# A change to a kernel

A Trainium2 kernel in raw Bass. Each change is traced through the code before it is run; then its result is given, and at the end why.

## The inputs

From the reference program:

~~~python
kernel_name = 'mk_gps_d1_gnn_r8_82fce6'
~~~

The reference program's inputs, by name, type and shape:

~~~text
x: float32 [6250, 256]
src: int32 [106250]
dst: int32 [106250]
edge_attr_16: float32 [106250, 16]
L0_gnn_W1: float32 [256, 256]
L0_gnn_att_src1: float32 [8, 32]
L0_gnn_att_dst1: float32 [8, 32]
L0_gnn_W_e1: float32 [16, 256]
L0_gnn_att_e1: float32 [8, 32]
L0_gnn_b1: float32 [256]
L0_gnn_W2: float32 [256, 256]
L0_gnn_att_src2: float32 [8, 32]
L0_gnn_att_dst2: float32 [8, 32]
L0_gnn_W_e2: float32 [16, 256]
L0_gnn_att_e2: float32 [8, 32]
L0_gnn_b2: float32 [256]
L0_mix_W_qkv: float32 [256, 768]
L0_mix_b_qkv: float32 [768]
L0_mix_W_out: float32 [256, 256]
L0_mix_b_out: float32 [256]
L0_ffn_router_w1: float32 [256, 128]
L0_ffn_router_b1: float32 [128]
L0_ffn_router_w2: float32 [128, 6]
L0_ffn_router_b2: float32 [6]
L0_ffn_expert_w1: float32 [6, 256, 256]
L0_ffn_expert_b1: float32 [6, 256]
L0_ffn_expert_w2: float32 [6, 256, 256]
L0_ffn_expert_b2: float32 [6, 256]
L0_ffn_expert_w3: float32 [6, 256, 256]
L0_ffn_expert_b3: float32 [6, 256]
~~~

## The kernel

This version passes the check below. Parts that the changes do not touch are left out, as marked.

~~~python
from contextlib import ExitStack
import numpy as np
import concourse.bass as bass
from concourse import mybir
F32 = mybir.dt.float32
BF16 = mybir.dt.bfloat16
I32 = mybir.dt.int32
U32 = mybir.dt.uint32
ALU = mybir.AluOpType
ACT = mybir.ActivationFunctionType
AX = mybir.AxisListType
P = 128
N = 6250
# ... lines 14 to 19 left out
NB = 50
NP = NB * P
GT = P // H
NG = -(-E // (P * GT))
# ... lines 24 to 28 left out
WIN = P + 1
BIG = 1e38
# ... lines 31 to 33 left out
CH = 2 * P
# ... lines 35 to 43 left out
def build(nc, x, src_t, dst_t, dst_g, first_row, last_row, edge_b, W1, as1, ad1, We1, ae1, b1, W2, as2, ad2, We2,
          ae2, b2, Wqkv, bqkv, Wout, bout, rw1, rb1, rw2, rb2, ew1, eb1, ew2, eb2, ew3, eb3, out):
    with ExitStack() as top:
# ... lines 47 to 57 left out
        same = sb("same", [P, NG, P + 1], BF16)
# ... lines 59 to 67 left out
        row_iota = sb("row_iota", [P, P])
# ... lines 69 to 85 left out
        slots = nc.dram_tensor("slots", (TT * P, F), F32).ap()
# ... lines 87 to 99 left out
def prepare(nc, sb, pb, sem, v):
    ident, sep, same = v["ident"], v["sep"], v["same"]
    begins, ends_sep, ends_same, fix_rows = v["begins"], v["ends_sep"], v["ends_same"], v["fix_rows"]
    src_sb, rel, islast, first_sb = v["src_sb"], v["rel"], v["islast"], v["first_sb"]
    row_iota, hsel = v["row_iota"], v["hsel"]
    wext, wedge, gbias = v["wext"], v["wedge"], v["gbias"]
    wq, bq, vw, bvw, cst = v["wq"], v["bq"], v["vw"], v["bvw"], v["cst"]
    with ExitStack() as ctx:
        def tmp(name, shape, dt=F32):
            return sb(name, shape, dt, ctx)
# ... lines 110 to 150 left out
        load(first_b[:], v["first_row"].broadcast_to((P, T)))
        load(last_b[:], v["last_row"].broadcast_to((P, T)))
# ... lines 153 to 156 left out
        for k in range(GT):
            load(dg[H * k:H * k + H], v["dst_g"][:, k, :].unsqueeze(0).broadcast_to((H, NG, P)))
        for l in range(2):
            W, a_s, a_d, W_e, a_e = ((v[f"{n}{l + 1}"]) for n in ("W", "as", "ad", "We", "ae"))
            load(wext[:, :, l, 0:F], W.rearrange("(a p) f -> p a f", p=P))
            for j, a in enumerate((a_s, a_d, a_e)):
                load(att[:, 3 * l + j, :], a.rearrange("(a h) c -> a (h c)", a=1).broadcast_to((P, F)))
# ... lines 164 to 169 left out
        load(bq[:], bqkv[:, 0:F].broadcast_to((P, F)))
        load(wv[:], Wqkv[:, 2 * F:3 * F].rearrange("(a p) f -> p a f", p=P))
        load(wo[:], v["Wout"].rearrange("(a p) f -> p a f", p=P))
        load(bo[:], v["bout"].rearrange("(a f) -> a f", a=1).broadcast_to((P, F)))
# ... lines 174 to 184 left out
        def _(pool):
            nc.gpsimd.iota(pcol[:], pattern=[[0, 1]], base=0, channel_multiplier=1).then_inc(s_iota, 1)
            nc.gpsimd.iota(irow[:], pattern=[[1, P]], base=0, channel_multiplier=0).then_inc(s_iota, 1)
            nc.gpsimd.iota(ihead[:].rearrange("p a (h c) -> p a h c", c=C), pattern=[[4, 2], [1, 4], [0, C]],
# ... lines 189 to 194 left out
            nc.gpsimd.tensor_scalar(sep[:], same[:], BIG, -BIG, ALU.mult, ALU.add).then_inc(s_sep, 1)
        @block.vector
        def _(vec):
# ... lines 198 to 202 left out
            nc.vector.tensor_copy(row_iota[:], irow[:])
# ... lines 204 to 207 left out
            nc.vector.tensor_scalar(ident[:], row_iota[:], bitsf[:, 3:4], None, ALU.is_equal)
            nc.vector.tensor_scalar(bmask[:], row_iota[:, 0:H], bitsf[:, 2:3], None, ALU.is_equal)
# ... lines 210 to 214 left out
            nc.vector.memset(same[:, :, 0:1], 0.0)
            nc.vector.memset(same[:, :, P:P + 1], 0.0)
# ... lines 217 to 221 left out
            nc.vector.tensor_tensor(same[:, :, 1:P], dg[:, :, 1:P], dg[:, :, 0:P - 1], ALU.is_equal).then_inc(s_same, 1)
            vec.drain()
            nc.vector.tensor_single_scalar(ends_sep[:], begins[:], -BIG, ALU.mult)
            nc.vector.tensor_scalar(ends_same[:], begins[:], -1.0, 1.0, ALU.mult, ALU.add)
            for l in range(2):
                for j, to in ((0, wext[:, :, l, F:F + H]), (1, wext[:, :, l, F + H:ROW])):
                    nc.vector.tensor_tensor(prod[:], wext[:, :, l, 0:F],
                                            att[:, 3 * l + j, :].unsqueeze(1).broadcast_to((P, 2, F)), ALU.mult)
# ... lines 230 to 232 left out
                nc.vector.tensor_tensor(prod[:, 0, :], we[:, l, :], att[:, 3 * l + 2, :], ALU.mult)
# ... lines 234 to 236 left out
                nc.vector.tensor_tensor(wedge[:, l], we_h[:, l, :].unsqueeze(1).broadcast_to((P, H, H)),
                                        bmask[:].unsqueeze(2).broadcast_to((P, H, H)), ALU.mult)
# ... lines 239 to 241 left out
            nc.vector.tensor_single_scalar(means[:, 0:3], means[:, 0:3], 1.0 / F, ALU.mult)
# ... lines 243 to 246 left out
            for a in range(2):
                nc.vector.tensor_scalar(bvb[:, a, :], ones[:], bv[:, a:a + 1], None, ALU.mult)
# ... lines 249 to 269 left out
def blocks(nc, sb, pb, sem, v):
# ... lines 271 to 273 left out
    with ExitStack() as ctx:
        def tmp(name, shape, dt=F32):
            return sb(name, shape, dt, ctx)
# ... lines 277 to 314 left out
        def run(eng, step):
# ... lines 316 to 323 left out
        def _(sp):
            sp.dma_start(wk[:], v["Wqkv"][:, F:2 * F].rearrange("(a p) f -> p a f", p=P)).then_inc(s["w_in"], 16)
            sp.dma_start(bk[:], v["bqkv"].rearrange("(a f) -> a f", a=1)[:, F:2 * F].broadcast_to((P, F))).then_inc(s["w_in"], 16)
# ... lines 327 to 329 left out
            def fetch(n, q):
                sp.wait_ge(s["xn"], n + 1)
                sp.dma_start(xb[:, q], x[bass.ds(n * CH, CH), :].rearrange("(b p) f -> p b f", p=P)).then_inc(s[f"x{q}"], 16)
# ... lines 333 to 337 left out
        def _(pool):
            nc.gpsimd.iota(inode[:], pattern=[[P, NB]], base=0, channel_multiplier=1).then_inc(s["mask"], 1)
            with pool.Fori(0, NCH) as n:
                pool.wait_ge(s["mv"], n + 1)
                nc.gpsimd.tensor_tensor(rstd[:], epsb[:], cst[:, 0:1].broadcast_to((P, 2)), ALU.pow).then_inc(s["rstd"], 1)
            pool.wait_ge(s["fin"], 1)
            nc.gpsimd.tensor_tensor(inv[:], norm[:], cst[:, 1:2].broadcast_to((P, 2)), ALU.pow).then_inc(s["finp"], 1)
        @block.vector
        def _(vec):
# ... lines 347 to 355 left out
            nc.vector.tensor_single_scalar(kmean[:], kmean[:], 1.0 / F, ALU.mult)
# ... lines 357 to 370 left out
            def normalise(n, u):
# ... lines 372 to 375 left out
                for b in range(2):
                    op = nc.vector.tensor_scalar(xn[:, u, b, 0:F], xb[:, q, b, :], mv[:, b, 0:1], rstd[:, b:b + 1],
                                                 ALU.subtract, ALU.mult)
                op.then_inc(s["xn"], 1)
            def centre(n):
                vec.wait_ge(s["k"], n + 1)
                nc.vector.tensor_tensor(kc[:], ps_k[:].rearrange("p (b f) -> p b f", b=2),
                                        bk[:].unsqueeze(1).broadcast_to((P, 2, F)), ALU.add).then_inc(s["kc"], 1)
            def keys(n, q):
# ... lines 385 to 387 left out
                nc.vector.reciprocal(inv[:], inv[:])
                vec.drain()
                nc.vector.tensor_tensor(inv[:], inv[:], nmask[:, bass.ds(2 * n, 2)], ALU.mult)
                vec.drain()
                vec.wait_ge(s["kx"], n + 1)
                for b in range(2):
                    nc.vector.tensor_scalar(k2r[:, q, b, :], k2[:, b, :], inv[:, b:b + 1], None, ALU.mult)
                vec.drain()
                nc.vector.tensor_tensor(k4[:, q], k2r[:, q], k2r[:, q], ALU.mult).then_inc(s["k2r"], 1)
# ... lines 397 to 406 left out
            run(vec, step)
# ... lines 408 to 415 left out
            nc.vector.reciprocal(inv[:], inv[:])
            vec.drain()
            nc.vector.tensor_single_scalar(inv[:], inv[:], float(N) ** -0.5, ALU.mult)
            vec.drain()
            for a in range(2):
                op = nc.vector.tensor_scalar(kxs[:, a, :], ps_kx[a][:, 0:F + 1], inv[:, a:a + 1], None, ALU.mult)
# ... lines 422 to 429 left out
        def _(act):
# ... lines 431 to 444 left out
            def rows(n, q, h):
# ... lines 446 to 452 left out
                act.dma_start(table[bass.ds(n * CH, CH), :].rearrange("(b p) f -> p b f", p=P), row[:, q]
# ... lines 454 to 464 left out
            run(act, step)
# ... lines 466 to 468 left out
        def _(pe):
# ... lines 470 to 475 left out
                        op = nc.tensor.transpose(turn[:, a * CH + b * P:a * CH + b * P + P], xn[:, u, b, a * P:a * P + P], ident[:])
                op.then_inc(s["turned"], 1)
            def key_products(n):
                pe.wait_ge(s["copied"], n + 1)
                if not isinstance(n, int) or n > 0:
                    pe.wait_ge(s["kc"], n)
                for b in range(2):
                    for a in range(2):
                        op = nc.tensor.matmul(ps_k[:, b * F:b * F + F], xnT[:, a, b * P:b * P + P], wk[:, a, :],
                                              start=(a == 0), stop=(a == 1))
                op.then_inc(s["k"], 1)
            def row_products(n):
                pe.wait_ge(s["rectified"], n + 1)
                if not isinstance(n, int) or n > 0:
                    pe.wait_ge(s["rowc"], n)
                for b in range(2):
                    for a in range(2):
                        op = nc.tensor.matmul(ps_row[b][:, 0:ROW], hT[:, a, b * P:b * P + P], wext[:, a, 0, :],
                                              start=(a == 0), stop=(a == 1))
                op.then_inc(s["row"], 1)
            def sums(n, u, first=False, end=False):
                pe.wait_ge(s["k2r"], n + 2)
                for b in range(2):
                    for a in range(2):
                        nc.tensor.matmul(ps_kx[a][:, 0:F + 1], k2r[:, u % 2, b, a * P:a * P + P], xn[:, u, b, :],
                                         start=first and b == 0, stop=end and b == 1, skip_group_check=True)
                        op = nc.tensor.matmul(ps_kx[a][:, F + 1:F + 2], k4[:, u % 2, b, a * P:a * P + P], ones[:], start=False,
                                              stop=end and b == 1, skip_group_check=True)
                op.then_inc(s["kx"], 1)
            def step(n, u, h, more=True):
                key_products(n)
                if not isinstance(n, int) or n > 0:
                    sums(n - 1, (u + 3) % 4, first=isinstance(n, int) and n == 1)
                if more:
                    turns(n + 1, (u + 1) % 4)
                row_products(n)
            pe.sem_inc(s["kx"], 2)
            pe.sem_inc(s["row"], 1)
            pe.wait_ge(s["setup"], 1)
            turns(0, 0)
            run(pe, step)
            sums(NCH - 1, (NCH - 1) % 4, end=True)
            pe.wait_ge(s["fin"], 2)
            pe.wait_ge(s["rowc"], NCH)
            for b in range(2):
                for a in range(2):
                    nc.tensor.transpose(ps_end[:, b * F + a * P:b * F + a * P + P], kxs[:, a, b * P:b * P + P], ident[:])
            for a in range(2):
                nc.tensor.transpose(ps_k[0:1, a * P:a * P + P], kxs[:, a, F:F + 1], ident[:])
            for b in range(2):
                op = nc.tensor.matmul(ps_row[0][0:1, 0:F], bv2[:, b:b + 1], wvo[:, b, :], start=(b == 0), stop=(b == 1))
            op.then_inc(s["fins"], 1)
            pe.wait_ge(s["fin"], 3)
            for a in range(2):
                for b in range(2):
                    nc.tensor.matmul(turn[:, a * F:a * F + F], kxT[:, b, a * P:a * P + P], vw[:, b, :],
                                     start=(b == 0), stop=False)
                op = nc.tensor.matmul(turn[:, a * F:a * F + F], ksT[:, a * P:a * P + P], bvwk[:], start=False, stop=True)
            op.then_inc(s["fins"], 1)
def edges(nc, sb, pb, sem, v):
    layer = v["layer"]
    ident, acc, sep, same, ends = v["ident"], v["acc"], v["sep"], v["same"], v["ends"]
    parts, src_sb, rel, islast = v["parts"], v["src_sb"], v["rel"], v["islast"]
    first_sb, row_iota, wedge = v["first_sb"], v["row_iota"], v["wedge"]
    table = v["table"][layer]
    with ExitStack() as ctx:
        def tmp(name, shape, dt=F32):
            return sb(f"e{layer}_{name}", shape, dt, ctx)
        idx = tmp("idx", [P, 2, GT], I32)
        rows = [tmp(f"rows{q}", [P, GT, ROW]) for q in range(2)]
        win = tmp("win", [P, 2, GT, H])
        eattr = tmp("eattr", [P, 2, 2, P])
        hot = tmp("hot", [P, 2, GT, WIN])
        hotT = tmp("hotT", [P, 4, P])
        sepg = tmp("sepg", [P, P + 1], BF16)
        al = tmp("al", [P, P])
        lr = tmp("lr", [P, P])
# ... lines 553 to 559 stand in the diff
        msg = tmp("msg", [P, 4, F])
# ... lines 561 to 566 stand in the diff
        s = {n: sem(f"e{layer}_{n}", ctx) for n in names}
        s_on = sem(f"e{layer}_on", ctx)
        ctx.callback(clear_semaphores, nc, [*s.values(), s_on])
        block = ctx.enter_context(nc.Block())
        def plain(eng):
            eng.wait_ge(s_on, 1)
        @block.sync
        def _(sp):
            first = [sp.alloc_register(f"e{layer}_sp{k}") for k in range(GT)]
            def fetch(g, q):
                sp.wait_ge(s["scores"], g + 1)
                plain(sp)
                sp.reg_load(first, first_sb[0:1, bass.ds(g * GT, GT)])
                for k in range(GT):
                    at = sp.snap(first[k], min_val=0, max_val=N)
                    sp.dma_start(win[:, q, k, :], table[bass.ds(at, P), F + H:ROW]).then_inc(s[f"win{q}"], 16)
                sp.dma_start(eattr[:, q], v["edge_b"][:, bass.ds(g * 2, 2), :]).then_inc(s[f"eattr{q}"], 16)
            with sp.Fori(0, NG // 2) as i:
                for q in range(2):
                    fetch(2 * i + q, q)
        @block.gpsimd
        def _(pool):
            pool.sem_inc(s_on, 1)
            def gather(g, q):
                pool.wait_ge(s["idx"], g + 1)
                for k in range(GT):
                    pool.wait_ge(s["msg"], 16 * g + k + 1)
                    pool.nop(nofuse=True)
                    nc.gpsimd.indirect_dma_start(
                        out=rows[q][:, k, :], out_offset=None, in_=table,
                        in_offset=bass.IndirectOffsetOnAxis(ap=idx[:, q, k:k + 1], axis=0)).then_inc(s[f"rows{q}"], 16)
            with pool.Fori(0, NG // 2) as i:
                for q in range(2):
                    gather(2 * i + q, q)
        @block.vector
        def _(vec):
            def one_hots(g, q, r):
                if not isinstance(g, int) or g > 1:
                    vec.wait_ge(s["sum"], 16 * g + 4 * r - 12)
# ... lines 606 to 612 stand in the diff
                if k == 0:
                    vec.wait_ge(s["probT"], g + 1)
                vec.wait_ge(s["sum"], 16 * g + 16 + k - 3)
                nc.vector.tensor_tensor(
                    msg[:, k % 4, :].rearrange("p (h c) -> p h c", c=C),
                    rows[q][:, k, 0:F].rearrange("p (h c) -> p h c", c=C),
                    ps_pr[q][:, H * k:H * k + H].unsqueeze(2).broadcast_to((P, H, C)), ALU.mult).then_inc(s["msg"], 1)
            def indices(g, q):
                nc.vector.tensor_copy(idx[:, q, :], src_sb[:, bass.ds(g * GT, GT)]).then_inc(s["idx"], 1)
            def leaky(g, q, i, more=True):
                vec.wait_ge(s[f"rows{q}"], 256 * i + 256)
                if more:
                    indices(g + 2, q)
                vec.wait_ge(s["scores"], g + 3)
                plain(vec)
                nc.vector.tensor_tensor(al[:].rearrange("p (k h) -> p k h", h=H),
                                        ps_al[:, 0:P].rearrange("p (k h) -> p k h", h=H), rows[q][:, :, F:F + H], ALU.add)
                vec.drain()
                nc.vector.scalar_tensor_tensor(lr[:], al[:], 0.2, al[:], ALU.mult, ALU.max).then_inc(s["leaky"], 1)
            def highest(g):
                nc.vector.tensor_copy(sepg[:], sep[:, bass.ds(g, 1), :].rearrange("p a b -> p (a b)"))
                vec.drain()
                vec.wait_ge(s["turned"], g + 1)
                nc.vector.tensor_tensor_scan(peak[:], sepg[:, 0:P], ps_al[:, P:2 * P], -BIG, ALU.add, ALU.max)
                vec.drain()
            def less_highest(g):
                nc.vector.tensor_tensor_scan(seg[:, ::-1], sepg[:, 1:P + 1][:, ::-1], peak[:, ::-1], -BIG, ALU.add, ALU.max)
                vec.drain()
                nc.vector.tensor_tensor(less[:], ps_al[:, P:2 * P], seg[:], ALU.subtract).then_inc(s["less"], 1)
# ... lines 642 to 648 stand in the diff
                nc.vector.tensor_tensor_scan(tot[:, ::-1], sepg[:, 1:P + 1][:, ::-1], run[:, ::-1], -BIG, ALU.add, ALU.max)
                vec.drain()
                nc.vector.tensor_copy(ends[:, bass.ds(g, 1), :, 1:2].rearrange("p a b c -> p (a b c)"), tot[:, 0:P:P - 1])
                nc.vector.tensor_single_scalar(run[:], tot[:], 1e-16, ALU.add)
                vec.drain()
            def inverse():
                nc.vector.reciprocal(seg[:], run[:])
                vec.drain()
# ... lines 657 to 663 stand in the diff
                    message(g, q, k)
                    if softmax and k == 1:
                        one_hots(n, p, 3)
                    if ahead and k == 5:
                        one_hots(g + 2, q, 0)
                    if softmax and k == 6:
                        leaky(n, p, i if p == 1 else i + 1, more=ahead)
                    if softmax and k == 7:
                        highest(n)
                    if softmax and k == 8:
                        less_highest(n)
                    if ahead and k == 9:
                        one_hots(g + 2, q, 1)
                    if softmax and k == 10:
                        running(n)
                    if softmax and k == 11:
                        whole(n)
                    if softmax and k == 12:
                        inverse()
                    if softmax and k == 13:
                        probability(n)
                    if ahead and k == 14:
# ... lines 686 to 691 stand in the diff
                one_hots(0, 0, r)
            for r in range(3):
                one_hots(1, 1, r)
            leaky(0, 0, 0)
            highest(0)
            less_highest(0)
            running(0)
            whole(0)
            inverse()
            probability(0)
            with vec.Fori(0, NG // 2 - 1) as i:
                step(2 * i, 0, i)
                step(2 * i + 1, 1, i)
            step(NG - 2, 0, NG // 2 - 1, ahead=False)
            step(NG - 1, 1, NG // 2 - 1, softmax=False, ahead=False)
        @block.scalar
        def _(act):
            first = [act.alloc_register(f"e{layer}_act{k}") for k in range(GT)]
            def hot_copy(g, r):
                act.wait_ge(s["hotT"], 4 * g + r + 1)
# ... lines 712 to 718 stand in the diff
                plain(act)
                nc.scalar.activation(acc[:, :, bass.ds(at[k], P)], ps_sum[k % 4][:, :, 0:P], ACT.Copy).then_inc(s["window"], 1)
                nc.scalar.activation(parts[:, bass.ds(g * GT + k, 1)].rearrange("p t a b -> p (t a) b"),
                                     ps_sum[k % 4][:, :, 0:P + 1:P], ACT.Copy).then_inc(s["taken"], 1)
            def step(g, q, softmax=True, ahead=True):
                act.reg_load(first, first_sb[0:1, bass.ds(g * GT, GT)])
                at = [act.snap(first[k], min_val=0, max_val=N) for k in range(GT)]
                for k in range(GT):
                    window(g, k, at)
                    if softmax and k == 1:
                        hot_copy(g + 1, 3)
                    if softmax and k == 8:
                        exps(g + 1)
                    if ahead and k in (5, 9, 14):
                        hot_copy(g + 2, {5: 0, 9: 1, 14: 2}[k])
            act.sem_inc(s["window"], 1)
            act.sem_inc(s["taken"], 4)
            act.sem_inc(s["ex"], 1)
            for r in range(4):
                hot_copy(0, r)
            exps(0)
            for r in range(3):
                hot_copy(1, r)
            with act.Fori(0, NG // 2 - 1) as i:
                step(2 * i, 0)
                step(2 * i + 1, 1)
            step(NG - 2, 0, ahead=False)
            step(NG - 1, 1, softmax=False, ahead=False)
        @block.tensor
        def _(pe):
            def turn_hot(g, q, r):
                pe.wait_ge(s["hot"], 4 * g + r + 1)
                for k in range(4):
                    op = nc.tensor.transpose(ps_hot[:, k * P:k * P + P], hot[:, q, 4 * r + k, 0:P], ident[:])
                op.then_inc(s["hotT"], 1)
            def scores(g, q, r, i):
                if r == 0:
                    if not isinstance(g, int) or g > 0:
                        pe.wait_ge(s["less"], g)
                    pe.wait_ge(s[f"win{q}"], 256 * i + 256)
                    pe.wait_ge(s[f"eattr{q}"], 16 * i + 16)
                    for a in range(2):
                        nc.tensor.matmul(ps_al[:, 64 * a:64 * a + 64], eattr[:, q, a, :],
                                         wedge[:, layer].rearrange("p b h -> p (b h)"), start=(a == 0), stop=False,
                                         skip_group_check=True)
                pe.wait_ge(s["hotTc"], 4 * g + r + 1)
                for k in range(4):
                    m = H * (4 * r + k)
                    op = nc.tensor.matmul(ps_al[:, m:m + H], hotT[:, k, :], win[:, q, 4 * r + k, :], start=False,
                                          stop=(r == 3 and k == 3), skip_group_check=True)
                if r == 3:
                    op.then_inc(s["scores"], 1)
            def turn_alpha(g):
                pe.wait_ge(s["leaky"], g + 1)
                nc.tensor.transpose(ps_al[:, P:2 * P], lr[:], ident[:]).then_inc(s["turned"], 1)
            def turn_prob(g, q):
                pe.wait_ge(s["prob"], g + 1)
                nc.tensor.transpose(ps_pr[q][:, 0:P], prob[:], ident[:]).then_inc(s["probT"], 1)
            def total(g, q, k):
                pe.wait_ge(s["msg"], 16 * g + 32 + k + 1)
                pe.wait_ge(s["taken"], 16 * g + k + 1)
                for a in range(2):
                    op = nc.tensor.matmul(ps_sum[k % 4][:, a, 0:WIN], msg[:, k % 4, a * P:a * P + P], hot[:, q, k, :],
                                          start=(a == 0), stop=True, skip_group_check=True)
                op.then_inc(s["sum"], 1)
            def step(g, q, i, softmax=True, ahead=True):
                n, p, m, j = g + 1, 1 - q, g + 2, i + 1
                for k in range(GT):
                    total(g, q, k)
                    if softmax and k == 1:
                        turn_hot(n, p, 3)
                    if softmax and k == 2:
                        scores(n, p, 3, None)
                    if softmax and k == 6:
                        turn_alpha(n)
                    if ahead and k in (9, 10, 15):
                        scores(m, q, {9: 0, 10: 1, 15: 2}[k], j)
                    if ahead and k in (5, 9, 14):
                        turn_hot(m, q, {5: 0, 9: 1, 14: 2}[k])
                    if softmax and k == 13:
                        turn_prob(n, p)
            def ahead_of_all(g, rounds):
                for r in range(rounds):
                    turn_hot(g, g, r)
                    scores(g, g, r, 0)
            pe.sem_inc(s["sum"], 16)
            pe.sem_inc(s["scores"], 2)
            ahead_of_all(0, 4)
            turn_alpha(0)
            turn_prob(0, 0)
            ahead_of_all(1, 3)
            with pe.Fori(0, NG // 2 - 1) as i:
                step(2 * i, 0, i)
                step(2 * i + 1, 1, i)
            step(NG - 2, 0, NG // 2 - 1, ahead=False)
            step(NG - 1, 1, NG // 2 - 1, softmax=False, ahead=False)
def join(nc, sb, pb, sem, v):
    layer, acc, ends, parts = v["layer"], v["acc"], v["ends"], v["parts"]
    ident, hsel, wext, gbias, fix_rows = v["ident"], v["hsel"], v["wext"], v["gbias"], v["fix_rows"]
    begins, sep, same = v["begins"], v["ends_sep"], v["ends_same"]
# ... lines 819 to 822 left out
    with ExitStack() as ctx:
        def tmp(name, shape, dt=F32):
            return sb(f"j{layer}_{name}", shape, dt, ctx)
# ... lines 826 to 829 left out
        ex, weight = fwd, mx
# ... lines 831 to 838 left out
        ps = [pb(f"j{layer}_{q}", [P, 512], ctx) for q in range(4)]
        ps_row = [[pb(f"j{layer}_row{q}{k}", [P, 512], ctx) for k in range(2)] for q in range(2)]
        names = ("pick", "picked", "less", "ex", "weight", "inv", "spread", "taken", "total", "hT", "row", "rowc",
# ... lines 842 to 846 left out
        def _(sp):
            def store(n, q):
                sp.wait_ge(s["rowc"], n + 3)
                sp.dma_start(result[bass.ds(n * CH, CH), :].rearrange("(b p) f -> p b f", p=P), row[:, q]
# ... lines 851 to 867 left out
        def _(pe):
            def pick(what, f):
# ... lines 870 to 872 left out
                for k in range(4):
                    m = H * (4 * f + k)
                    op = nc.tensor.matmul(ps[f][0:H, 2 * NG * k:2 * NG * k + 2 * NG], ident[:, m:m + H], ends[:, :, :, what],
                                          start=True, stop=True, skip_group_check=True)
                op.then_inc(s["pick"], 1)
            def spread(of, half, f, bank):
                nc.tensor.matmul(ps[bank][:, 0:Q], hsel[0:H, half, :], of[:, f * Q:f * Q + Q], start=True, stop=True
# ... lines 880 to 932 left out
        def _(act):
            def entries(t):
                return t.rearrange("p (g f k e) -> p f k g e", g=NG, f=4, k=4)
            def picked(what, f):
                act.wait_ge(s["pick"], 4 * what + f + 1)
                nc.scalar.activation(entries((mx, sm)[what][:])[:, f],
                                     ps[f][0:H, 0:Q].rearrange("p (k g e) -> p k g e", k=4, e=2), ACT.Copy
                                     ).then_inc(s["picked"], 1)
            def biased(n, q):
                act.wait_ge(s["row"], n + 1)
                act.wait_ge(s["on"], 1)
                for h in range(2):
                    op = nc.scalar.activation(hT[:, q, h, :], acc[:, h, bass.ds(n * CH, CH)], FUNC,
# ... lines 946 to 966 left out
            act.wait_ge(s["less"], 1)
            nc.scalar.activation(ex[:], top[:], ACT.Exp).then_inc(s["ex"], 1)
# ... lines 969 to 981 left out
        def _(vec):
            vec.wait_ge(s["picked"], 4)
            nc.vector.tensor_tensor_scan(fwd[:], sep[0:H, 0:L], mx[:], -BIG, ALU.add, ALU.max)
            vec.drain()
            nc.vector.tensor_tensor_scan(top[:, ::-1], sep[0:H, 1:L + 1][:, ::-1], fwd[:, ::-1], -BIG, ALU.add, ALU.max)
            vec.drain()
            nc.vector.tensor_tensor(top[:], mx[:], top[:], ALU.subtract).then_inc(s["less"], 1)
            vec.wait_ge(s["picked"], 8)
            vec.wait_ge(s["ex"], 1)
            nc.vector.tensor_tensor(weight[:], ex[:], sm[:], ALU.mult)
            vec.drain()
            nc.vector.tensor_tensor(weight[:, 1:L:2], weight[:, 1:L:2], begins[0:H, 1:L:2], ALU.mult).then_inc(s["weight"], 1)
            vec.wait_ge(s["weight"], 1)
            nc.vector.tensor_tensor_scan(fwd[:], same[0:H, 0:L], weight[:], 0.0, ALU.mult, ALU.add)
            vec.drain()
            nc.vector.tensor_tensor_scan(top[:, ::-1], sep[0:H, 1:L + 1][:, ::-1], fwd[:, ::-1], -BIG, ALU.add, ALU.max)
# ... lines 998 to 1000 left out
            nc.vector.reciprocal(inv[:], inv[:]).then_inc(s["inv"], 1)
            for half in range(2):
                for f in range(4):
                    vec.wait_ge(s["spread"], 4 * half + f + 1)
                    nc.vector.tensor_tensor(
                        a[:, f * Q:f * Q + Q].rearrange("p (t e) -> p t e", e=2),
                        ps[f][:, 0:Q].rearrange("p (t e) -> p t e", e=2),
                        parts[:, f * Q // 2:f * Q // 2 + Q // 2, half, :], ALU.mult).then_inc(s["taken"], 1)
                vec.drain()
                nc.vector.tensor_tensor_scan(b[:], same[:, 0:L], a[:], 0.0, ALU.mult, ALU.add)
                vec.drain()
                nc.vector.tensor_tensor(b[:], b[:], begins[:, 1:L + 1], ALU.mult)
                vec.drain()
                nc.vector.tensor_tensor_scan(a[:, ::-1], same[:, 1:L + 1][:, ::-1], b[:, ::-1], 0.0, ALU.mult, ALU.add)
# ... lines 1015 to 1017 left out
            for half in range(2):
                for f in range(2):
                    vec.wait_ge(s["spread"], 8 + 2 * half + f + 1)
                    op = nc.vector.tensor_tensor(total[:, half, f * Q:f * Q + Q], total[:, half, f * Q:f * Q + Q],
                                                 ps[2 * half + f][:, 0:Q], ALU.mult)
# ... lines 1023 to 1033 left out
def front(nc, sb, pb, sem, v):
# ... lines 1035 to 1037 left out
    with ExitStack() as ctx:
        def tmp(name, shape, dt=F32):
            return sb("f_" + name, shape, dt, ctx)
# ... lines 1041 to 1072 left out
        later += [(eb3[:], v["eb3"].rearrange("(a e) f -> a e f", a=1).broadcast_to((P, NEXP, F)))]
        small = [(rw1[:], v["rw1"].rearrange("(a p) f -> p a f", p=P)),
                 (rb1[:], v["rb1"].rearrange("(p b) -> p b", b=1)), (rw2[:], v["rw2"]),
                 (rb2[:], v["rb2"].rearrange("(a f) -> a f", a=1).broadcast_to((P, NEXP)))]
# ... lines 1077 to 1079 left out
        for j in range(TT // 12):
            later.append((slots[j * 12 * P:(j + 1) * 12 * P, :].rearrange("(b p) f -> p b f", p=P),
                           zero[:].unsqueeze(1).broadcast_to((P, 12, F))))
        @block.sync
        def _(sp):
            def step(n, i, k):
# ... lines 1086 to 1089 left out
                if there(n + 2):
                    q, at = (k + 2) % 2, (n + 2) * CH
                    sp.wait_ge(s["base"], n + 3)
                    sp.dma_start(xb[:, q], x[bass.ds(at, CH), :].rearrange("(b p) f -> p b f", p=P)).then_inc(s[f"x{q}"], 16)
                    sp.dma_start(cb[:, q], conv[bass.ds(at, CH), :].rearrange("(b p) f -> p b f", p=P)).then_inc(s[f"c{q}"], 16)
                if there(n - 1):
                    sp.wait_ge(s["x2"], n)
                    sp.dma_start(x2_out[bass.ds((n - 1) * CH, CH), :].rearrange("(b p) f -> p b f", p=P), x2[:, (k - 1) % 4]
# ... lines 1098 to 1104 left out
        def _(pool):
            nc.gpsimd.memset(zero[:], 0.0).then_inc(s["zero"], 1)
            def step(n, i, k):
                m, q, u = n + 2, (k + 2) % 2, (k + 2) % 4
                if there(m):
                    pool.wait_ge(s["eps"], m + 1)
                    nc.gpsimd.tensor_tensor(rstd[:, 0], eps[:, 0], cst[:, 0:1].broadcast_to((P, 2)), ALU.pow).then_inc(s["rstd"], 1)
                if there(n + 1):
                    pool.wait_ge(s["qss"], n + 2)
                    nc.gpsimd.tensor_tensor(qs[:, 4:6], qs[:, 2:4], cst[:, 1:2].broadcast_to((P, 2)), ALU.pow).then_inc(s["qsr"], 1)
                if there(m):
# ... lines 1116 to 1125 left out
                    nc.gpsimd.tensor_tensor(x2[:, u], x2[:, u], bvw[:].unsqueeze(1).broadcast_to((P, 2, F)), ALU.add
                                            ).then_inc(s["base"], 1)
                if there(n):
                    pool.wait_ge(s["eps2"], n + 1)
                    nc.gpsimd.tensor_tensor(rstd[:, 1], eps[:, 1], cst[:, 0:1].broadcast_to((P, 2)), ALU.pow).then_inc(s["rstd2"], 1)
            run_chunks(pool, step)
        @block.vector
        def _(vec):
# ... lines 1134 to 1141 left out
            def centred(src, to, w, done):
                for b in range(2):
                    op = nc.vector.tensor_scalar(to[:, b, :], src[:, b, :], mv[:, w, b, 0:1], rstd[:, w, b:b + 1],
                                                 ALU.subtract, ALU.mult)
                op.then_inc(s[done], 1)
            def step(n, i, k):
# ... lines 1148 to 1153 left out
                if there(n + 1):
                    vec.wait_ge(s["q"], n + 2)
                    nc.vector.tensor_tensor(qc[:], ps_q[:].rearrange("p (b f) -> p b f", b=2),
                                            bq[:].unsqueeze(1).broadcast_to((P, 2, F)), ALU.add).then_inc(s["qc"], 1)
                if there(n - 2):
                    vec.wait_ge(s["lg"], n - 1)
                    nc.vector.tensor_tensor(logits[:, bass.ds(2 * n - 4, 2), :],
                                            ps_r[:, CH:CH + 2 * NEXP].rearrange("p (b e) -> p b e", b=2),
                                            rb2[:].unsqueeze(1).broadcast_to((P, 2, NEXP)), ALU.add).then_inc(s["lgc"], 1)
# ... lines 1163 to 1171 left out
                if there(n + 1):
# ... lines 1173 to 1175 left out
                    nc.vector.reciprocal(qs[:, 6:8], qs[:, 0:2])
                    vec.drain()
                    vec.wait_ge(s["qsr"], n + 2)
                    nc.vector.tensor_tensor(qs[:, 4:6], qs[:, 4:6], qs[:, 6:8], ALU.mult)
# ... lines 1180 to 1182 left out
                    nc.vector.reciprocal(qs[:, 4:6], qs[:, 4:6])
                    vec.drain()
                    nc.vector.tensor_tensor(qs[:, 4:6], qs[:, 4:6], qs[:, 6:8], ALU.mult)
                    vec.drain()
                    for b in range(2):
                        op = nc.vector.tensor_scalar(q2[:, b, :], q2[:, b, :], qs[:, 4 + b:5 + b], None, ALU.mult)
# ... lines 1189 to 1200 left out
        def _(act):
            def turned(ps, to, wait, at, done):
                act.wait_ge(s[wait], at)
                nc.scalar.activation(to, ps[:].rearrange("p (a m) -> p a m", a=2), ACT.Copy).then_inc(s[done], 1)
            def step(n, i, k):
# ... lines 1206 to 1221 left out
                if there(n - 1):
                    turned(ps_y, yT[:], "yt", n, "ytc")
                    nc.scalar.activation(yn_all[:, bass.ds(2 * n - 2, 2), :], yn[:, (k - 1) % 2], ACT.Copy).then_inc(s["kept"], 1)
# ... lines 1225 to 1231 left out
        def _(pe):
            def turn(of, ps, done):
                for a in range(2):
                    for b in range(2):
                        op = nc.tensor.transpose(ps[:, a * CH + b * P:a * CH + b * P + P], of[:, b, a * P:a * P + P], ident[:])
# ... lines 1237 to 1290 left out
def dispatch(nc, sb, pb, sem, v):
    row_iota, logits, yn_all, slots = (v[k] for k in ("row_iota", "logits", "yn_all", "slots"))
    weight, place, owner = v["weight"], v["place"], v["owner"]
    with ExitStack() as ctx:
        def tmp(name, shape, dt=F32):
            return sb("d_" + name, shape, dt, ctx)
        top = tmp("top", [P, NB, 8])
        prob = tmp("prob", [P, NB, 8])
# ... lines 1299 to 1303 left out
        both = tmp("both", [P, NB, NEXP])
# ... lines 1305 to 1322 left out
        s_iota, s_less, s_ex, s_gap, s_e, s_both, s_ps, s_place, s_put = (
            sem("d_" + n, ctx) for n in ("iota", "less", "ex", "gap", "e", "both", "ps", "place", "put"))
        block = ctx.enter_context(nc.Block())
        @block.gpsimd
        def _(pool):
            nc.gpsimd.iota(pcol[:], pattern=[[0, 1]], base=0, channel_multiplier=1).then_inc(s_iota, 1)
            nc.gpsimd.iota(it[:], pattern=[[1, TT + 4]], base=0, channel_multiplier=0).then_inc(s_iota, 1)
# ... lines 1330 to 1337 left out
        def _(act):
            act.wait_ge(s_less, 1)
            nc.scalar.activation(prob[:, :, 0:NEXP], logits[:], ACT.Exp).then_inc(s_ex, 1)
            act.wait_ge(s_gap, 1)
            nc.scalar.activation(a2[:], a1[:], ACT.Exp).then_inc(s_e, 1)
# ... lines 1343 to 1349 left out
        def _(vec):
            nc.vector.memset(prob[:, :, NEXP:8], -1.0)
# ... lines 1352 to 1355 left out
            nc.vector.tensor_tensor(logits[:], logits[:], a1[:].unsqueeze(2).broadcast_to((P, NB, NEXP)), ALU.subtract
# ... lines 1357 to 1361 left out
            nc.vector.tensor_scalar(below[:], row_iota[:], pcolf[:], None, ALU.is_gt)
            vec.wait_ge(s_ex, 1)
            nc.vector.tensor_reduce(a1[:], prob[:, :, 0:NEXP], AX.X, ALU.add)
            vec.drain()
            nc.vector.reciprocal(a1[:], a1[:])
            vec.drain()
            nc.vector.tensor_tensor(prob[:, :, 0:NEXP], prob[:, :, 0:NEXP], a1[:].unsqueeze(2).broadcast_to((P, NB, NEXP)),
                                    ALU.mult)
            vec.drain()
            for b in range(NB):
                nc.vector.max(top[:, b, :], prob[:, b, :])
            vec.drain()
            for b in range(NB):
                nc.vector.max_index(at8[:, b, :], top[:, b, :], prob[:, b, :])
# ... lines 1376 to 1379 left out
            for j in range(2):
                nc.vector.tensor_tensor(sel[:, j], row_iota[:, 0:NEXP].unsqueeze(1).broadcast_to((P, NB, NEXP)),
                                        atf[:, :, j:j + 1].broadcast_to((P, NB, NEXP)), ALU.is_equal)
# ... lines 1383 to 1387 left out
            nc.vector.reciprocal(weight[:, :, 0], a1[:])
            vec.drain()
            nc.vector.tensor_tensor(weight[:, :, 1], weight[:, :, 0], a2[:], ALU.mult)
            vec.wait_ge(s_ps, 1)
            blocks_of = ps_block[:, 0:NB * NEXP].rearrange("p (b e) -> p b e", e=NEXP)
            for e in range(NEXP):
                nc.vector.tensor_tensor_scan(upto[:, e, :], onb[:], blocks_of[:, :, e], 0.0, ALU.mult, ALU.add)
# ... lines 1395 to 1403 left out
            nc.vector.tensor_tensor_scan(ends[:], onb[:, 0:NEXP], tilesf[:], 0.0, ALU.mult, ALU.add)
            vec.drain()
            nc.vector.tensor_tensor(tilesf[:], ends[:], tilesf[:], ALU.subtract)
            nc.vector.tensor_tensor(past[:], itf[:].unsqueeze(2).broadcast_to((P, TT + 4, NEXP - 1)),
                                    ends[:, 0:NEXP - 1].unsqueeze(1).broadcast_to((P, TT + 4, NEXP - 1)), ALU.is_ge)
            vec.drain()
            nc.vector.tensor_reduce(ownf[:], past[:], AX.X, ALU.add)
            nc.vector.tensor_single_scalar(tilesf[:], tilesf[:], float(P), ALU.mult)
# ... lines 1412 to 1416 left out
            nc.vector.tensor_tensor(pos[:], pos[:], tilesf[:].unsqueeze(1).broadcast_to((P, NB, NEXP)), ALU.add)
            vec.drain()
            for j in range(2):
                nc.vector.tensor_tensor(pick[:], sel[:, j], pos[:], ALU.mult)
# ... lines 1421 to 1424 left out
def experts(nc, sb, pb, sem, v):
    ident, slots, made, owner = v["ident"], v["slots"], v["made"], v["owner"]
    ew, eb, eb3 = v["ew"], v["eb"], v["eb3b"]
    with ExitStack() as ctx:
        def tmp(name, shape, dt=F32):
            return sb("x_" + name, shape, dt, ctx)
# ... lines 1431 to 1444 left out
        def _(sp):
            def load(t, k):
                sp.wait_ge(s["yt"], t + 1)
                sp.dma_start(y[:, k, :], slots[bass.ds(t * P, P), :]).then_inc(s[f"y{k}"], 16)
            def store(t, k):
                sp.wait_ge(s["oc"], t + 3)
                sp.dma_start(made[bass.ds(t * P, P), :], res[:, k, :]).then_inc(s[f"out{k}"], 16)
# ... lines 1452 to 1465 left out
        def _(act):
# ... lines 1467 to 1469 left out
            with act.Fori(0, TT // 4) as i:
                act.reg_load(regs, owner[0:1, bass.ds(4 * i, 4)])
                for k in range(4):
# ... lines 1473 to 1481 left out
                    for a in range(2):
                        op = nc.scalar.activation(h1[:, a, :], ps_1[q][:, a * P:a * P + P], ACT.Relu,
                                                  bias=eb[:, 0, bass.ds(e, 1), a:a + 1].rearrange("p e a -> p (e a)"))
                    op.then_inc(s["h1c"], 1)
        @block.vector
        def _(vec):
            regs = [vec.alloc_register(f"x_vec{k}") for k in range(6)]
            def weights(k, e):
                nc.vector.tensor_copy(w[:, k % 2].rearrange("p m a f -> p m (a f)"),
                                      ew[:, 0:2, bass.ds(e, 1)].rearrange("p m e a f -> p m (e a f)")).then_inc(s["w"], 1)
            def four(i, first):
                vec.reg_load(regs, owner[0:1, bass.ds(4 * i, 6)])
# ... lines 1494 to 1498 left out
                for k in range(4):
# ... lines 1500 to 1504 left out
                    for a in range(2):
                        op = nc.vector.tensor_scalar(h2[:, a, :], ps_2[q][:, a * P:a * P + P],
                                                     eb[:, 1, bass.ds(e, 1), a:a + 1].rearrange("p e a -> p (e a)"), 0.0,
# ... lines 1508 to 1514 left out
                    nc.vector.tensor_tensor(res[:, k, :], ps_3[q][:, 0:F], eb3[:, bass.ds(e, 1), :].rearrange("p e f -> p (e f)"),
# ... lines 1516 to 1522 left out
        def _(pe):
# ... lines 1524 to 1530 left out
            def products(k, m, ps, of, done):
                for a in range(2):
                    for h in range(2):
                        op = nc.tensor.matmul(ps[k % 2][:, a * P:a * P + P], w[:, k % 2, m, h, a * P:a * P + P],
# ... lines 1535 to 1545 left out
            def third(t, k, e):
# ... lines 1547 to 1549 left out
                for h in range(2):
                    op = nc.tensor.matmul(ps_3[k % 2][:, 0:F], h2[:, h, :],
                                          ew[:, 2, bass.ds(e, 1), h, :].rearrange("p e f -> p (e f)"), start=(h == 0), stop=(h == 1))
                op.then_inc(s["o"], 1)
            def four(i, begin=False, end=False):
                pe.reg_load(regs, owner[0:1, bass.ds(4 * i, 4)])
# ... lines 1556 to 1576 left out
def combine(nc, sb, pb, sem, v):
    made, x2_out, weight, place, out = v["made"], v["x2_out"], v["weight"], v["place"], v["out"]
    BL = 5
    with ExitStack() as ctx:
# ... lines 1581 to 1587 left out
        def _(sp):
            def group(n, q, i):
                if not isinstance(i, int):
                    sp.wait_ge(s[f"out{q}"], 16 * i)
                sp.dma_start(x2[:, q], x2_out[bass.ds(n * BL * P, BL * P), :].rearrange("(b p) f -> p b f", p=P)
                             ).then_inc(s[f"x{q}"], 16)
            def store(n, q):
                sp.wait_ge(s["sum"], n + 3)
                sp.dma_start(out[bass.ds(n * BL * P, BL * P), :].rearrange("(b p) f -> p b f", p=P), x2[:, q]
# ... lines 1597 to 1608 left out
        def _(pool):
            with pool.Fori(0, NB // BL // 2) as i:
                for q in range(2):
                    n = 2 * i + q
                    pool.wait_ge(s["sum"], n + 1)
                    nc.gpsimd.tensor_copy(idx[:, q], place[:, bass.ds(n * BL, BL), :]).then_inc(s["idx"], 1)
# ... lines 1615 to 1622 left out
        def _(vec):
            vec.sem_inc(s["sum"], 2)
            with vec.Fori(0, NB // BL // 2) as i:
                for q in range(2):
# ... lines 1627 to 1629 left out
                    nc.vector.tensor_copy(w[:, q], weight[:, bass.ds(n * BL, BL), :])
                    vec.drain()
                    for j in range(2):
                        for b in range(BL):
                            op = nc.vector.scalar_tensor_tensor(x2[:, q, b, :], r[q][:, b, j, :], w[:, q, b, j:j + 1],
                                                                x2[:, q, b, :], ALU.mult, ALU.add)
# ... lines 1636 to 1674 left out
~~~

## The check

Each version is built for the chip and then run in the instruction-level simulator with its race detector on. The run must end, and the outputs must be finite and agree with the reference within bounds. A version can fail by a data race, a semaphore race, a deadlock, NaN or inf, wrong values, a read of memory that it has not written, or a refusal by the build. The simulator fills memory that was never written with NaN and refuses most reads of bytes that still belong to an earlier tile.

## Change 1, to the kernel above

~~~diff
--- before.py
+++ after.py
@@ -553,7 +553,6 @@
         peak = tmp("peak", [P, P])
         seg = tmp("seg", [P, P])
         less = tmp("less", [P, P])
-        ex = tmp("ex", [P, P])
         run = tmp("run", [P, P])
         tot = tmp("tot", [P, P])
         prob = tmp("prob", [P, P])
@@ -561,6 +560,8 @@
         ps_al = pb(f"e{layer}_ps_al", [P, 512], ctx)
         ps_pr = [pb(f"e{layer}_ps_pr{q}", [P, 512], ctx) for q in range(2)]
         ps_hot = pb(f"e{layer}_ps_hot", [P, 512], ctx)
+        ex = ps_al[:, 2 * P:3 * P]
+        iota = ps_pr[0][:, 2 * P:3 * P]
         ps_sum = [pb(f"e{layer}_ps_sum{q}", [P, 2, F], ctx) for q in range(4)]
         names = ("idx", "rows0", "rows1", "win0", "win1", "eattr0", "eattr1", "hot", "hotT", "hotTc",
                  "scores", "leaky", "turned", "less", "ex", "prob", "probT", "msg", "sum", "window", "taken")
@@ -606,7 +607,7 @@
                 plain(vec)
                 nc.vector.tensor_copy(hot[:, q, 4 * r:4 * r + 4, P:P + 1],
                                       islast[:, bass.ds(g * GT + 4 * r, 4)].unsqueeze(2))
-                nc.vector.tensor_tensor(hot[:, q, 4 * r:4 * r + 4, 0:P], row_iota[:].unsqueeze(1).broadcast_to((P, 4, P)),
+                nc.vector.tensor_tensor(hot[:, q, 4 * r:4 * r + 4, 0:P], iota.unsqueeze(1).broadcast_to((P, 4, P)),
                                         rel[:, bass.ds(g * GT + 4 * r, 4)].unsqueeze(2).broadcast_to((P, 4, P)),
                                         ALU.is_equal).then_inc(s["hot"], 1)
             def message(g, q, k):
@@ -642,7 +643,7 @@
                 nc.vector.tensor_copy(ends[:, bass.ds(g, 1), :, 0:1].rearrange("p a b c -> p (a b c)"), seg[:, 0:P:P - 1])
             def running(g):
                 vec.wait_ge(s["ex"], g + 2)
-                nc.vector.tensor_tensor_scan(run[:], same[:, bass.ds(g, 1), 0:P].rearrange("p a b -> p (a b)"), ex[:],
+                nc.vector.tensor_tensor_scan(run[:], same[:, bass.ds(g, 1), 0:P].rearrange("p a b -> p (a b)"), ex,
                                              0.0, ALU.mult, ALU.add)
                 vec.drain()
             def whole(g):
@@ -657,7 +658,7 @@
             def probability(g):
                 if not isinstance(g, int) or g > 0:
                     vec.wait_ge(s["probT"], g)
-                nc.vector.tensor_tensor(prob[:], ex[:], seg[:], ALU.mult).then_inc(s["prob"], 1)
+                nc.vector.tensor_tensor(prob[:], ex, seg[:], ALU.mult).then_inc(s["prob"], 1)
             def step(g, q, i, softmax=True, ahead=True):
                 n, p = g + 1, 1 - q
                 for k in range(GT):
@@ -686,6 +687,8 @@
                         one_hots(g + 2, q, 2)
             vec.sem_inc(s["msg"], 32)
             vec.wait_ge(s_on, 1)
+            nc.vector.tensor_copy(iota, row_iota[:])
+            vec.drain()
             indices(0, 0)
             indices(1, 1)
             for r in range(4):
@@ -712,7 +715,7 @@
                 nc.scalar.activation(hotT[:], ps_hot[:].rearrange("p (k e) -> p k e", k=4), ACT.Copy).then_inc(s["hotTc"], 1)
             def exps(g):
                 act.wait_ge(s["less"], g + 1)
-                nc.scalar.activation(ex[:], less[:], ACT.Exp).then_inc(s["ex"], 1)
+                nc.scalar.activation(ex, less[:], ACT.Exp).then_inc(s["ex"], 1)
             def window(g, k, at):
                 act.wait_ge(s["window"], 16 * g + k + 1)
                 act.wait_ge(s["sum"], 16 * g + 16 + k + 1)
~~~

### Trace

1. The hunks in order.
- The SBUF tile `ex` [P, P] F32 is removed.
- `ex = ps_al[:, 2*P:3*P]` is added: columns 256 to 383 of the `ps_al` bank. `iota = ps_pr[0][:, 2*P:3*P]` is added: the same columns of the `ps_pr[0]` bank.
- `one_hots` reads `iota` in place of `row_iota`.
- `running` reads `ex` as the second operand of its scan.
- `probability` reads `ex`.
- The Vector prologue gains a copy of `row_iota` into `iota` and a drain.
- `exps` on Scalar writes `ex` in PSUM. No semaphore changes.

2. Space and legality. SBUF shrinks by 512 bytes per partition. PSUM keeps eight tiles of one bank each: `ps_al`, two `ps_pr`, `ps_hot` and four `ps_sum` (2 x 256 fp32 = 2 KiB). Columns 256 to 383 lie inside the 512. Both new writes are fp32, so the 4-byte write rule holds. Could a Vector instruction now have two PSUM inputs? `one_hots` has `iota` and `rel` (SBUF), the scan has `same` (SBUF) and `ex`, and `probability` has `ex` and `seg` (SBUF). Each has one PSUM tensor, and that closes it.

3. Are the bytes overwritten by the PE? `scores` writes columns 0 to 127 of `ps_al`, and `turn_alpha` writes `ps_al[:, P:2 * P]`. `turn_prob` writes `ps_pr[q][:, 0:P]`. None names columns 256 to 383. The `start=(a == 0)` matmul clears written bits over the bank but not its data, and no matmul accumulates onto `ex` or `iota`. The values survive.

4. Who writes `iota` before the first read? `nc.vector.tensor_copy(iota, row_iota[:])` stands after `vec.wait_ge(s_on, 1)` and before `one_hots(0, 0, r)`, with `vec.drain()` between. All of that is on Vector. No NaN is read. `ex` is written by `exps(0)`, whose increment `running(0)` waits for with `ex >= 2` (one increment is the seed). That also closes.

5. The Trainium skill's PSUM page says that two different engines touching the same bank and 32-partition quadrant at once collide, even at disjoint columns, and asks for guarding by bank. So the question is which waits separate ACT and Vector accesses to `ex` from PE writes into `ps_al`. Prologue first. `exps(0)` waits `less >= 1`. The PE has issued `turn_alpha(0)`, which Vector waited for in `highest(0)`, and then stands at `turn_prob(0, 0)` on `prob >= 1`. That comes after `probability(0)`, which reads `ex` last. `ahead_of_all(1, 3)` follows. The prologue is ordered.

6. First loop trip, g = 0, n = 1, m = 2. On ACT at k = 8, `window(0, 8)` is followed by `exps(1)`: `wait_ge(s["less"], 2)`, then the write to `ps_al[:, 256:384]`. On the PE at k = 9, `total(0, 9)` is followed by `scores(2, 0, 0, 1)`: `wait_ge(s["less"], 2)`, `win0 >= 512`, `eattr0 >= 32`, then two matmuls into `ps_al[:, 0:128]`. Both are released by the same `less` increment. Does `total(0, 9)` order them otherwise? It waits `msg >= 42`, meaning Vector's message 9, which Vector issues after `less_highest(1)` without waiting for `ex`. It also waits `taken >= 10`. With a seed of 4 that needs six windows, k = 0 to 5, so ACT can still be before k = 8.

7. Could the `hotTc` wait order them? It stands after the two `eattr` matmuls. For r = 0 it asks `hotTc >= 9`, the copy `hot_copy(2, 0)` that ACT makes at k = 5, before `exps(1)`. The DMA waits belong to `win` and `eattr`, neither of which depends on `ex`. So the ACT write of `ex` and the PE writes of `scores(2, 0, 0, 1)` are unordered in one bank over all 128 partitions.

8. The Vector side. At k = 10 Vector runs `running(1)`, waiting `ex >= 3`, and scans over `ps_al[:, 256:384]`. The PE at k = 9 and k = 10 issues `scores(2, 0, 0, 1)` and `scores(2, 0, 1, 1)`. The latter waits `hotTc >= 10`, from `hot_copy(2, 1)` at ACT k = 9. ACT's queue is in order, so that copy follows `exps(1)`, but nothing makes it follow Vector's read. The PE needs `msg` 43 for `total(0, 10)`, which comes from message 10, issued before `running(1)`. Both then proceed together, so Vector's read of `ex` and the PE's sixteen-column matmuls into `ps_al` are also unordered. The pairing repeats on every trip with `ahead=True`, such as a middle g.

9. `probability(1)` at k = 13 reads `ex`. The next PE write to `ps_al` is `scores(2, 0, 2, 1)` at k = 15, behind `total(0, 15)`, which needs message 15. Vector issues that message after `probability(1)`, in order on its queue. This place is ordered. In the last two steps `ahead=False`, so no scores of a later group run and the fault is absent there, save for `scores(n, p, 3, None)` at k = 2, which precedes that group's `ex`.

10. `iota` in `ps_pr[0]`. With g = 1, q = 1, the next group is n = 2, p = 0. At PE k = 13, `turn_prob(2, 0)` waits `prob >= 3` and writes `ps_pr[0][:, 0:128]`. Vector at k = 14, after `probability(2)` and message 14, runs `one_hots(3, 1, 2)`, which waits `sum >= 16*3 + 8 - 12 = 44`. With the seed of 16, that is satisfied by total 11 of group 1 (16 + 16 + 12 = 44), before `turn_prob(2, 0)`. The first `probT` wait for this transpose is at k = 0 of the next step. So a second bank conflict exists: a Vector read of `iota` against a PE transpose. The SBUF `row_iota` had no such contact.

11. Deadlock and semaphore counts: no increment or wait changed, so the cycles and thresholds are those of the code before the change. `seg` and `run` keep their in-queue order.

12. Weighing. The bytes are disjoint and all values are written, so NaN, wrong bytes and a refusal are not indicated. The earliest fault is `exps(1)` on ACT and `running(1)` on Vector against `scores(2, 0, ...)` on the PE in the `ps_al` bank. The `ps_pr[0]` conflict follows one step later. Both the ACT write and the PE write hang on the same `less` increment, and the Vector scan of 128 elements spans many short matmuls, so overlap is likely and no semaphore prevents it. The forecast is a data race report of the PSUM bank kind.

Verdict before the run: it fails with a data race (chance of passing: 6 in 100).

### Result

The version failed with a data race.

~~~text
PsumBankConflict: PSUM bank conflict (core 0): PE WRITE(e0_ps_al) and the earlier Activation WRITE(e0_ps_al) both use PSUM bank 0, partitions 0-31, and nothing orders them: the earlier instruction is Activation instruction #235 and engine PE is only synchronized with Activation instructions through #227.
Prior Instruction I-2806 : ACT Activation wait:S[e0_less]>=R[Activation_tmp_2740] out=[dt.float32@e0_ps_al_set+256:[[512, 128], [1, 128]]] in=[dt.float32@e0_less_set:[[128, 128], [1, 128]], 0, 1, 0] func=ActivationFunctionType.Exp  update:S[e0_ex]++1
Current Instruction I-3889 :  PE Matmult wait:S[e0_eattr0]>=R[PE_tmp_3886] out=[dt.float32@e0_ps_al_set:[[512, 128], [1, 64]]] in=[dt.float32@wedge_set:[[128, 128], [1, 64]], dt.float32@e0_eattr_set:[[512, 128], [1, 128]]] start_tensor_calc=True stop_tensor_calc=False tile_size=(128, 128) tile_position=(0, 0) 
~~~

## Trying a fix

Step 6 found this pair: Activation instruction #235 is the write to `e0_ps_al` from column 256, the current PE matmul the first `eattr` one in `scores`, synchronized only through #227. Waiting for `prob` also covers step 8's reads; a `probT` wait mends step 10.

~~~diff
--- before.py
+++ after.py
@@ -685,4 +685,6 @@
                         probability(n)
                     if ahead and k == 14:
+                        if p == 0:
+                            vec.wait_ge(s["probT"], n + 1)
                         one_hots(g + 2, q, 2)
             vec.sem_inc(s["msg"], 32)
@@ -758,5 +760,5 @@
                 if r == 0:
                     if not isinstance(g, int) or g > 0:
-                        pe.wait_ge(s["less"], g)
+                        pe.wait_ge(s["prob"], g)
                     pe.wait_ge(s[f"win{q}"], 256 * i + 256)
                     pe.wait_ge(s[f"eattr{q}"], 16 * i + 16)
~~~

The count `prob >= g` follows every read of the previous `ex`, hence the ACT write. The risk is deadlock: PE stops at k = 9, while Vector's message 13 needs `sum >= 16g + 26`, exactly seed 16 plus totals 0 to 9, already issued. At k = 14 the `probT` wait needs only total 13 and `prob`, both supplied earlier. Both cycles stay open, space is unchanged, and no other `iota` read overlaps a transpose. Chance of passing: 88 in 100.

The patched version passed the check.

The pass shows that with both waits the check finds neither a bank conflict nor a deadlock; the patched version was not run on a chip. It cures the fault and keeps `ex` and `iota` in PSUM. The PE now stands at k = 9 until Vector's `probability(n)` at k = 13 has read `ex`. No run tested either wait alone. Total 13 stands behind `scores` at k = 9 and 10 in the PE queue, so the `probT` wait also takes in their `win`, `eattr` and `hotTc` waits; none of these depends on anything that Vector issues after its `probT` wait.

## Why change 1 failed

The deciding rule, from the Trainium skill's PSUM page, goes by bank and quadrant, so disjoint columns leave two engines in conflict. Before the change `ex` and `row_iota` were SBUF tiles, outside that rule, and the `less` and `ex` semaphores between Scalar and Vector sufficed. A chip would be harmed if the accesses overlap: by that page the collision raises an error, and the ScalarE write is mostly dropped.

The trace in hindsight. Steps 6 and 7 decided it, and the message confirms the ACT and PE pair.

Step 8 says "the PE's sixteen-column matmuls"; they are `m:m+H` wide, and P // H = 16 gives H = 8 columns.

Step 9 says "This place is ordered", but it tested only the `scores` at k = 15. `message` 13 waits for `sum >= 26`, which is total 9, so `scores(2, 0, 1, 1)` at k = 10 could still be pending when `probability(1)` read `ex`. In the patched version that matmul queues behind the `prob >= 2` wait at k = 9.

The second fault, in step 10, recounts correctly (44 is total 11 of group 1), though no message shows it. In the patched version `one_hots` at k = 14 waits for that transpose when p is 0.

To carry over. When a tile moves from SBUF into spare columns of a PSUM bank, list every engine's reads and writes of that whole bank, and find the wait between any two from different engines that touch the same 32-partition quadrant, since disjoint columns within a quadrant protect nothing. Check each read against the earlier pending writes too, as well as the next one.
